# A change to a kernel

A Trainium2 kernel in Tile for eight cores. Each change is traced through the code before it is run; then its result is given, and at the end why.

## The inputs

From the reference program:

~~~python
kernel_name = 'mk_xattn_ffn_d1_seqx_r2_36c7b2'
~~~

The reference program's inputs, by name, type and shape, before any split over the cores:

~~~text
x: bfloat16 [32, 100, 512]
ctx_1024: bfloat16 [32, 722, 512]
L0_xattn_WQ: bfloat16 [512, 512]
L0_xattn_WK: bfloat16 [512, 512]
L0_xattn_WV: bfloat16 [512, 512]
L0_xattn_Wfc: bfloat16 [512, 512]
L0_xattn_bfc: bfloat16 [512]
L0_ffn_gate_w: bfloat16 [16, 512]
L0_ffn_Wg: bfloat16 [16, 1024, 512]
L0_ffn_Wu: bfloat16 [16, 1024, 512]
L0_ffn_Wd: bfloat16 [16, 512, 1024]
L0_ffn_Ws_g: bfloat16 [1024, 512]
L0_ffn_Ws_u: bfloat16 [1024, 512]
L0_ffn_Ws_d: bfloat16 [512, 1024]
~~~

## The kernel

This version passes the check below.

~~~python
import concourse.bass as bass
import concourse.tile as tile
from concourse import mybir
from concourse.masks import make_identity
from concourse.replica_groups import get_cc_xor_peer_info
BF = mybir.dt.bfloat16
F32 = mybir.dt.float32
ALU = mybir.AluOpType
ACT = mybir.ActivationFunctionType
AX = mybir.AxisListType.X
P = 128
NB = 4
T = 100
D = 512
DC = D // P
H = 16
DK = 32
E = 16
EL = 2
F = 1024
FC = F // P
CAP = 12
NT = NB * T
R = 8
SL = NB * CAP
NEG = -1e30
GROUP = [list(range(8))]
SEGS = [(0, 0, 0, 12, 0), (1, 0, 12, 4, 0), (1, 1, 0, 8, 4), (2, 1, 8, 8, 0), (2, 2, 0, 4, 8), (3, 2, 4, 12, 0)]
BLOCKS = {0: [0], 1: [0, 1], 2: [1, 2], 3: [2]}
def input_shard_spec():
    ax = ("core_a", "core_b", "hbm")
    return {
        "x": (ax, None, None),
        "ctx_1024": (ax, None, None),
        "L0_ffn_Wg": (ax, None, None),
        "L0_ffn_Wu": (ax, None, None),
        "L0_ffn_Wd": (ax, None, None),
    }
def kernel(tc, ins, outs):
    nc = tc.nc
    out = outs[0]
    x, ctx = ins["x"], ins["ctx_1024"]
    from contextlib import ExitStack
    es = ExitStack()
    with es:
        cp = es.enter_context(tc.tile_pool(name="const", bufs=1))
        wp = es.enter_context(tc.tile_pool(name="wts", bufs=1))
        ap = es.enter_context(tc.tile_pool(name="acts", bufs=1))
        sp = es.enter_context(tc.tile_pool(name="small", bufs=4))
        tp = es.enter_context(tc.tile_pool(name="tmp", bufs=3))
        att = ExitStack()
        aw = att.enter_context(tc.tile_pool(name="att", bufs=1))
        at = att.enter_context(tc.tile_pool(name="attmp", bufs=2))
        pp = es.enter_context(tc.tile_pool(name="ps", bufs=3, space=bass.MemoryType.PSUM))
        def ps(tag, shape, dt=F32):
            return pp.tile(shape, dt, name="ps_" + tag, tag=tag, bufs={"s": 2, "t": 2, "m": 2, "d": 2}[tag])
        xt = aw.tile([T, NB, D], BF, name="xt")
        ct = aw.tile([T, NB, D], BF, name="ct")
        bfc = cp.tile([T, D], BF, name="bfc")
        gw = cp.tile([E, D], BF, name="gw")
        nc.sync.dma_start(out=ct[:], in_=ctx[:, 0:T, :].rearrange("b t d -> t b d"))
        nc.scalar.dma_start(out=xt[:], in_=x[:, :, :].rearrange("b t d -> t b d"))
        def wload(name, src, rows, cols, wp=wp):
            t = wp.tile([P, cols // P, rows], BF, name=name)
            nc.sync.dma_start_transpose(out=t[:], in_=src)
            return t
        wk = wload("wk", ins["L0_xattn_WK"][:, :], D, D, aw)
        wq = wload("wq", ins["L0_xattn_WQ"][:, :], D, D, aw)
        wv = wload("wv", ins["L0_xattn_WV"][:, :], D, D, aw)
        nc.scalar.dma_start(out=bfc[:], in_=ins["L0_xattn_bfc"][:].unsqueeze(0).to_broadcast([T, D]))
        nc.scalar.dma_start(out=gw[:], in_=ins["L0_ffn_gate_w"][:, :])
        wfc = wload("wfc", ins["L0_xattn_Wfc"][:, :], D, D, aw)
        wsg = wload("wsg", ins["L0_ffn_Ws_g"][:, :], F, D)
        wsu = wload("wsu", ins["L0_ffn_Ws_u"][:, :], F, D)
        wsd = wload("wsd", ins["L0_ffn_Ws_d"][:, :], D, F)
        wg, wu, wd = [], [], []
        for e in range(EL):
            wg.append(wload("wg%d" % e, ins["L0_ffn_Wg"][e, :, :], F, D))
            wu.append(wload("wu%d" % e, ins["L0_ffn_Wu"][e, :, :], F, D))
        for e in range(EL):
            wd.append(wload("wd%d" % e, ins["L0_ffn_Wd"][e, :, :], D, F))
        zero = cp.tile([P, D], BF, name="zero")
        nc.vector.memset(zero[:].bitcast(F32), 0.0)
        ident = cp.tile([P, P], BF, name="ident")
        make_identity(nc, ident[:])
        mask = cp.tile([T, 4, T], BF, name="mask")
        nc.gpsimd.memset(mask[:], 0.0)
        nc.gpsimd.affine_select(out=mask[:], in_=mask[:], compare_op=ALU.is_ge, fill=NEG, base=0,
                                pattern=[[0, 4], [-1, T]], channel_multiplier=1)
        nhalf = cp.tile([T, NB], F32, name="nhalf")
        nc.vector.memset(nhalf[:], -0.5)
        onesP = cp.tile([P, T], F32, name="onesP")
        nc.vector.memset(onesP[:], 1.0)
        def stats(src, mv):
            st = sp.tile([T, 6], F32, name="st")
            nc.vector.bn_stats(st[:], src)
            nc.vector.bn_aggr(mv, st[:])
        def rstd_of(var, n):
            r = sp.tile([T, n], F32, name="rstd%d" % n)
            nc.vector.tensor_scalar(r[:], var, 1e-5, None, op0=ALU.add)
            nc.gpsimd.tensor_tensor(r[:], r[:], nhalf[:, :n], op=ALU.pow)
            return r
        man = ExitStack()
        man.enter_context(tc.manual_schedule(engines={mybir.EngineType.PE, mybir.EngineType.DVE, mybir.EngineType.Activation,
                                             mybir.EngineType.Pool}))
        kz = aw.tile([P, DC, 4, NT], BF, name="kz")
        for o in range(DC):
            (nc.vector if o < 2 else nc.gpsimd).memset(kz[:, o, :, :].bitcast(F32), 0.0)
        va = aw.tile([T, NB, H, DK + 1], BF, name="va")
        nc.gpsimd.memset(va[:, :, :, DK:DK + 1], 1.0)
        identf = cp.tile([P, P], F32, name="identf")
        make_identity(nc, identf[:])
        kT = aw.tile([P, DC, NT], BF, name="kT")
        qT = aw.tile([P, DC, NT], BF, name="qT")
        xT = aw.tile([P, DC, NT], BF, name="xT")
        cT = aw.tile([P, DC, NT], BF, name="cT")
        def warm(n, tag="s"):
            pz = ps(tag, [P, D])
            for _ in range(n):
                nc.tensor.matmul(pz[:], zero[:, 0:P], zero[:], start=True, stop=True)
        warm(7)
        for b in range(NB):
            pc = ps("t", [P, DC, T], BF)
            for c in range(DC):
                nc.tensor.transpose(pc[:, c, :], ct[:, b, c * P:(c + 1) * P], ident[:T, :T])
            nc.scalar.copy(cT[:, :, b * T:(b + 1) * T], pc[:])
        warm(2)
        mv1 = cp.tile([T, NB, 2], F32, name="mv1")
        rs1 = []
        def kz_copy(o):
            for i in range(4):
                s = slice(32 * i, 32 * i + 32)
                nc.vector.tensor_copy(kz[s, o, i, :], kT[s, o, :])
        def stats1(g):
            for b in (2 * g, 2 * g + 1):
                stats(xt[:, b, :], mv1[:, b, :])
            rs1.append(rstd_of(mv1[:, 2 * g:2 * g + 2, 1], 2))
        def norm1(b):
            xn = at.tile([T, D], BF, name="xn", bufs=4)
            nc.vector.tensor_scalar(xn[:], xt[:, b, :], mv1[:, b, 0:1], rs1[b // 2][:, b % 2:b % 2 + 1],
                                    op0=ALU.subtract, op1=ALU.mult)
            return xn
        def tr1(b, xn):
            px = ps("t", [P, DC, T], BF)
            for c in range(DC):
                nc.tensor.transpose(px[:, c, :], xn[:, c * P:(c + 1) * P], ident[:T, :T])
            nc.vector.tensor_copy(xT[:, :, b * T:(b + 1) * T], px[:])
        def st_v(b):
            pv = ps("d", [T, D])
            for c in range(DC):
                nc.tensor.matmul(pv[:], cT[:, c, b * T:(b + 1) * T], wv[:, c, :], start=c == 0, stop=c == DC - 1)
            nc.scalar.copy(va[:, b, :, 0:DK], pv[:].rearrange("p (h k) -> p h k", k=DK))
        stats1(0)
        stats1(1)
        for o in range(DC):
            pk = ps("m", [P, NT])
            for c in range(DC):
                nc.tensor.matmul(pk[:], wk[:, c, o * P:(o + 1) * P], cT[:, c, :], start=c == 0, stop=c == DC - 1)
            nc.scalar.copy(kT[:, o, :], pk[:])
        xn = [norm1(b) for b in range(NB)]
        for b in range(NB):
            tr1(b, xn[b])
        for o in range(DC):
            kz_copy(o)
        for o in range(DC):
            pq = ps("m", [P, NT])
            for c in range(DC):
                nc.tensor.matmul(pq[:], wq[:, c, o * P:(o + 1) * P], xT[:, c, :], start=c == 0, stop=c == DC - 1)
            nc.scalar.mul(qT[:, o, :], pq[:], DK ** -0.5)
        x1 = ap.tile([T, NB, D], F32, name="x1")
        for b in range(NB):
            nc.gpsimd.tensor_tensor(x1[:, b, :], xt[:, b, :], bfc[:], op=ALU.add)
        gwT = cp.tile([P, DC, E], F32, name="gwT")
        gsum = cp.tile([T, E], F32, name="gsum")
        ones = cp.tile([NB * E, T], F32, name="ones")
        nc.gpsimd.memset(ones[:], 1.0)
        jv = cp.tile([T, CAP], F32, name="jv")
        nc.gpsimd.iota(jv[:], pattern=[[1, CAP]], base=1, channel_multiplier=0, allow_small_or_imprecise_dtypes=True)
        wmat = ap.tile([T, NB, 2, EL, R, 16], BF, name="wmat")
        nc.gpsimd.memset(wmat[:].rearrange("p b k e r i -> p (b k e r i)").bitcast(F32), 0.0)
        hh = ap.tile([T, NB, D], BF, name="hh")
        hT = ap.tile([P, DC, NT], BF, name="hT")
        lg = ap.tile([T, NB, E], F32, name="lg")
        pex, pTs, yns, yTs, zs, rsb = {}, {}, {}, {}, {}, {}
        def st_a(b, o):
            bs = slice(b * T, (b + 1) * T)
            if o == 0:
                pex[b] = at.tile([T, H, T], BF, name="pex")
            s_ps = ps("s", [T, 4, T])
            nc.tensor.matmul(s_ps[:], ident[:T, :T], mask[:], start=True, stop=False)
            nc.tensor.matmul(s_ps[:], qT[:, o, bs], kz[:, o, :, bs], start=False, stop=True)
            nm = sp.tile([T, 4], F32, name="nm")
            nc.vector.tensor_reduce(nm[:], s_ps[:], axis=AX, op=ALU.max, negate=True)
            for i in range(4):
                nc.scalar.activation(pex[b][:, 4 * o + i, :], s_ps[:, i, :], ACT.Exp, bias=nm[:, i:i + 1])
        def st_b(b, g):
            if g == 0:
                pTs[b] = at.tile([T, H, T], BF, name="pT")
            pt = ps("t", [T, 8, T], BF)
            for h in range(8):
                nc.tensor.transpose(pt[:, h, :], pex[b][:, 8 * g + h, :], ident[:T, :T])
            nc.vector.tensor_copy(pTs[b][:, 8 * g:8 * g + 8, :], pt[:])
        def st_c(b, g):
            if g == 0:
                yns[b] = at.tile([T, H, DK], BF, name="yn")
            py = ps("m", [T, 8, DK + 1])
            for h in range(8):
                nc.tensor.matmul(py[:, h, :], pTs[b][:, 8 * g + h, :], va[:, b, 8 * g + h, :], start=True, stop=True)
            ri = sp.tile([T, 8], F32, name="ri")
            nc.vector.reciprocal(ri[:], py[:, :, DK])
            nc.vector.tensor_tensor(yns[b][:, 8 * g:8 * g + 8, :], py[:, :, 0:DK],
                                    ri[:].unsqueeze(2).to_broadcast([T, 8, DK]), op=ALU.mult)
        def st_d0(b):
            pyT = ps("d", [P, DC, T], BF)
            ynf = yns[b][:].rearrange("p h k -> p (h k)")
            for c in range(DC):
                nc.tensor.transpose(pyT[:, c, :], ynf[:, c * P:(c + 1) * P], ident[:T, :T])
            yTs[b] = at.tile([P, DC, T], BF, name="yT")
            nc.scalar.copy(yTs[b][:], pyT[:])
        def st_fc(b):
            pf = ps("d", [T, D])
            for c in range(DC):
                nc.tensor.matmul(pf[:], yTs[b][:, c, :], wfc[:, c, :], start=c == 0, stop=c == DC - 1)
            rsb[b] = pf
        def st_x1(b):
            nc.vector.tensor_tensor(x1[:, b, :], rsb[b][:], x1[:, b, :], op=ALU.add)
        def st_stat(b):
            mv = sp.tile([T, 2], F32, name="mv")
            stats(x1[:, b, :], mv[:])
            r = rstd_of(mv[:, 1:2], 1)
            rsb[b] = mv, r
        def st_ln(b):
            mv, r = rsb[b]
            nb = sp.tile([T, 1], F32, name="nb")
            nc.vector.scalar_tensor_tensor(nb[:], mv[:, 0:1], -1.0, r[:], op0=ALU.mult, op1=ALU.mult)
            nc.scalar.activation(hh[:, b, :], x1[:, b, :], ACT.Identity, bias=nb[:], scale=r[:])
            rsb[b] = r, nb
        def st_x1T(b):
            pxT = ps("d" if b < 1 else "s" if b < 3 else "t", [P, DC, T])
            for c in range(DC):
                nc.tensor.transpose(pxT[:, c, :], x1[:, b, c * P:(c + 1) * P], identf[:T, :T])
            zs[b] = at.tile([P, DC, T], F32, name="x1T", bufs=4)
            nc.scalar.copy(zs[b][:], pxT[:])
        def st_lg(b):
            pgl = ps("t", [T, E])
            for c in range(DC):
                nc.tensor.matmul(pgl[:], zs[b][:, c, :], gwT[:, c, :], start=c == 0, stop=c == DC - 1)
            r, nb = rsb[b]
            gm = sp.tile([T, E], F32, name="gm")
            nc.vector.tensor_scalar(gm[:], gsum[:], nb[:], None, op0=ALU.mult)
            nc.vector.scalar_tensor_tensor(lg[:, b, :], pgl[:], r[:], gm[:], op0=ALU.mult, op1=ALU.add)
        def st_hT(b):
            ph = ps("t", [P, DC, T], BF)
            for c in range(DC):
                nc.tensor.transpose(ph[:, c, :], hh[:, b, c * P:(c + 1) * P], ident[:T, :T])
            nc.scalar.copy(hT[:, :, b * T:(b + 1) * T], ph[:])
        def st_g():
            pg = ps("t", [P, DC, E], BF)
            for c in range(DC):
                nc.tensor.transpose(pg[:, c, :], gw[:, c * P:(c + 1) * P], ident[:E, :E])
            nc.vector.tensor_copy(gwT[:], pg[:])
            pg = ps("m", [T, E])
            for c in range(DC):
                nc.tensor.matmul(pg[:], onesP[:], gwT[:, c, :], start=c == 0, stop=c == DC - 1)
            nc.vector.tensor_copy(gsum[:], pg[:])
        hs = ap.tile([P, FC, NT], BF, name="hs")
        todo = [(pair, f) for pair in range(2) for f in range(FC)]
        pend_a, pend_d = [], []
        def up_pe(n):
            for _ in range(min(n, len(todo))):
                pair, f = todo.pop(0)
                ts = slice(pair * 2 * T, pair * 2 * T + 2 * T)
                fs = slice(f * P, (f + 1) * P)
                gu = ps("sm"[len(todo) % 2], [P, 2, 2 * T])
                for i, w in enumerate((wsg, wsu)):
                    for c in range(DC):
                        nc.tensor.matmul(gu[:, i, :], w[:, c, fs], hT[:, c, ts], start=c == 0, stop=c == DC - 1)
                pend_a.append((hs[:, f, ts], gu))
        def up_act(n):
            for _ in range(min(n, len(pend_a))):
                dst, gu = pend_a.pop(0)
                ga = tp.tile([P, 2 * T], BF, name="gs", bufs=6)
                nc.scalar.activation(ga[:], gu[:, 0, :], ACT.Gelu)
                pend_d.append((dst, ga, gu))
        def up_dve(n):
            for _ in range(min(n, len(pend_d))):
                dst, ga, gu = pend_d.pop(0)
                nc.vector.tensor_tensor(dst, ga[:], gu[:, 1, :], op=ALU.mult)
        def up(n):
            for _ in range(n):
                up_pe(1)
                up_act(1)
                up_dve(1)
        NU = 2 * NB
        def s_step(k):
            st_a(k // 2, 2 * (k % 2))
            st_a(k // 2, 2 * (k % 2) + 1)
        for k in range(NU - 1):
            s_step(k)
            if k < NB:
                st_v(k)
            if k == 0:
                st_g()
            b, odd = divmod(k, 2)
            if k >= 5 and odd:
                st_x1(b - 2)
            if k >= 2:
                st_c((k - 2) // 2, odd)
            if k >= 1:
                st_b((k - 1) // 2, (k - 1) % 2)
            if k >= 5 and odd:
                st_x1T(b - 2)
            if k >= 4 and not odd:
                st_fc(b - 2)
            if k >= 6 and not odd:
                st_stat(b - 3)
            if k >= 3 and odd:
                st_d0(b - 1)
        s_step(7)
        st_c(2, 1)
        st_b(3, 0)
        warm(3, "d")
        st_d0(2)
        st_c(3, 0)
        st_ln(0)
        st_b(3, 1)
        st_x1(1)
        st_fc(2)
        st_c(3, 1)
        st_x1T(1)
        st_hT(0)
        st_x1(2)
        st_d0(3)
        st_stat(1)
        st_x1T(2)
        st_stat(2)
        st_ln(1)
        st_fc(3)
        warm(2, "d")
        st_lg(0)
        st_hT(1)
        st_x1(3)
        st_stat(3)
        st_ln(2)
        up_pe(1)
        st_x1T(3)
        st_lg(1)
        up_pe(1)
        st_lg(2)
        st_hT(2)
        up_pe(1)
        st_ln(3)
        st_lg(3)
        up_pe(1)
        m = sp.tile([T, NB], F32, name="m")
        nc.vector.tensor_reduce(m[:], lg[:], axis=AX, op=ALU.max)
        nc.vector.tensor_tensor(lg[:], lg[:], m[:].unsqueeze(2).to_broadcast([T, NB, E]), op=ALU.subtract)
        ex = ap.tile([T, NB, E], F32, name="ex")
        nc.scalar.activation(ex[:], lg[:], ACT.Exp)
        st_hT(3)
        up_act(4)
        sm = sp.tile([T, NB], F32, name="sm")
        nc.vector.tensor_reduce(sm[:], ex[:], axis=AX, op=ALU.add)
        rs = sp.tile([T, NB], F32, name="rs")
        nc.vector.reciprocal(rs[:], sm[:])
        sc = ap.tile([T, NB, E], F32, name="sc")
        nc.vector.tensor_tensor(sc[:], ex[:], rs[:].unsqueeze(2).to_broadcast([T, NB, E]), op=ALU.mult)
        NE = NB * E
        pst = ps("d", [NE, T])
        nc.tensor.transpose(pst[:], sc[:].rearrange("p b e -> p (b e)"), identf[:T, :T])
        scT = ap.tile([NE, T], F32, name="scT")
        nc.vector.tensor_copy(scT[:], pst[:])
        m8a = sp.tile([NE, 8], F32, name="m8a")
        nc.vector.max(m8a[:], scT[:])
        sc2 = ap.tile([NE, T], F32, name="sc2")
        nc.vector.match_replace(sc2[:], m8a[:], scT[:], -1.0)
        up_dve(2)
        up_pe(2)
        up_act(2)
        m8b = sp.tile([NE, 8], F32, name="m8b")
        nc.vector.max(m8b[:], sc2[:])
        maskT = ap.tile([NE, T], F32, name="maskT")
        nc.vector.tensor_scalar(maskT[:], scT[:], m8b[:, 3:4], None, op0=ALU.is_ge)
        up_dve(1)
        posT = ap.tile([NE, T], F32, name="posT")
        nc.vector.tensor_tensor_scan(posT[:], ones[:], maskT[:], 0.0, op0=ALU.mult, op1=ALU.add)
        mposT = ap.tile([NE, T], BF, name="mposT")
        nc.vector.tensor_tensor(mposT[:], posT[:], maskT[:], op=ALU.mult)
        pmp = ps("d", [T, NE], BF)
        nc.tensor.transpose(pmp[:], mposT[:], ident[:NE, :NE])
        up_dve(2)
        up_pe(3)
        up_act(2)
        oh = ap.tile([T, NB, E, CAP], BF, name="oh")
        snd = ap.tile([P, R, EL, DC, NB, CAP], BF, name="snd")
        rcv = ap.tile([P, R, EL, DC, SL], BF, name="rcv")
        for b in range(NB):
            if b == 2:
                up_dve(1)
            nc.vector.tensor_tensor(oh[:, b, :, :], pmp[:, b * E:(b + 1) * E].unsqueeze(2).to_broadcast([T, E, CAP]),
                                    jv[:].unsqueeze(1).to_broadcast([T, E, CAP]), op=ALU.is_equal)
        for b in range(NB):
            for c2 in range(2):
                pd = ps("td"[c2], [P, 2, E * CAP])
                for c in range(2):
                    cc_ = 2 * c2 + c
                    nc.tensor.matmul(pd[:, c, :], hh[:, b, cc_ * P:(cc_ + 1) * P],
                                     oh[:, b, :, :].rearrange("p e j -> p (e j)"), start=True, stop=True)
                dst = snd[:, :, :, 2 * c2:2 * c2 + 2, b, :].rearrange("p s e c j -> p c (s e) j")
                src = pd[:].rearrange("p c (s j) -> p c s j", j=CAP)
                if c2:
                    nc.scalar.copy(dst, src)
                else:
                    nc.vector.tensor_copy(dst, src)
            up_dve(1)
            up_pe(1)
            up_act(1)
        att.close()
        fp = es.enter_context(tc.tile_pool(name="ffn", bufs=1))
        flat = rcv[:].rearrange("p r e c s -> p r (e c s)")
        with tc.collective(replica_groups=GROUP, shared_outs=[flat], sems=1) as cc:
            (sem0,) = cc.sems
            cc.remote_dma_broadcast_einops(flat, snd[:].rearrange("p r e c b j -> p r (e c b j)"),
                                           remote_sem=sem0, rearrange="R p S f -> S p R f")
            man.close()
            cc.wait_inc(sem0, 16, acquire=[rcv[:]])
        eos = [fp.tile([P, EL, D], BF, name="eos%d" % k) for k in range(3)]
        eor = [fp.tile([P, EL, D], BF, name="eor%d" % k) for k in range(3)]
        fin = [fp.tile([T, D], BF, name="fin%d" % b) for b in range(NB)]
        gat = [fp.tile([T, R, D], BF, name="gat%d" % b) for b in range(NB)]
        shared = [t[:] for t in eor] + [t[:] for t in gat]
        with tc.collective(replica_groups=GROUP, shared_outs=shared, sems=7) as cc:
            sem = list(cc.sems)
            wT = ap.tile([P, EL, 6, T], BF, name="wT")
            blk = {}
            n = 0
            for b in range(NB):
                for kk, k in enumerate(BLOCKS[b]):
                    blk[(b, k)] = n
                    n += 1
            for (b, k, i0, ni, j0) in SEGS:
                kk = BLOCKS[b].index(k)
                for e in range(EL):
                    nc.gpsimd.tensor_tensor(
                        wmat[:, b, kk, e, :, i0:i0 + ni],
                        oh[:, b, :, j0:j0 + ni].rearrange("p (r e) j -> p e r j", e=EL)[:, e, :, :],
                        sc[:, b, :].rearrange("p (r e) -> p e r", e=EL)[:, e, :].unsqueeze(2).to_broadcast([T, R, ni]),
                        op=ALU.mult)
            def ffn_up(wgt, wut, rhs_of, n, hdst, split):
                for f in range(FC):
                    fs = slice(f * P, (f + 1) * P)
                    g_ps, u_ps = ps("s", [P, n]), ps("m", [P, n])
                    for c in range(DC):
                        nc.tensor.matmul(g_ps[:], wgt[:, c, fs], rhs_of(c), start=c == 0, stop=c == DC - 1)
                    for c in range(DC):
                        nc.tensor.matmul(u_ps[:], wut[:, c, fs], rhs_of(c), start=c == 0, stop=c == DC - 1)
                    ga = tp.tile([P, NT], BF, name="ga")
                    nc.scalar.activation(ga[:, :n], g_ps[:], ACT.Gelu)
                    if split:
                        nc.vector.tensor_tensor(
                            hdst[:, f, :, :, :].rearrange("p k r i -> p r k i"),
                            ga[:, :n].rearrange("p (r k i) -> p r k i", r=R, k=3),
                            u_ps[:].rearrange("p (r k i) -> p r k i", r=R, k=3), op=ALU.mult)
                    else:
                        nc.vector.tensor_tensor(hdst[:, f, :], ga[:, :n], u_ps[:], op=ALU.mult)
            up_act(4)
            up_dve(4)
            up(2 * FC)
            for e in range(EL):
                pw = ps("t", [P, 6, T], BF)
                for (b, k), n in blk.items():
                    kk = BLOCKS[b].index(k)
                    nc.tensor.transpose(pw[:, n, :], wmat[:, b, kk, e, :, :].rearrange("p r i -> p (r i)"), ident[:T, :T])
                nc.vector.tensor_copy(wT[:, e, :, :], pw[:])
            def shared_down(b, po, stop):
                for f in range(FC):
                    nc.tensor.matmul(po[:], hs[:, f, b * T:(b + 1) * T], wsd[:, f, :], start=f == 0, stop=stop and f == FC - 1)
            for b in range(2):
                po = ps("t", [T, D])
                shared_down(b, po, True)
                nc.vector.tensor_tensor(x1[:, b, :], po[:], x1[:, b, :], op=ALU.add)
            he = [fp.tile([P, FC, 3, R, 16], BF, name="he%d" % e) for e in range(EL)]
            for e in range(EL):
                ffn_up(wg[e], wu[e], lambda c: rcv[:, :, e, c, :], R * SL, he[e], True)
            def expert_down(k):
                for e in range(EL):
                    pe2 = ps("t", [P, D])
                    for f in range(FC):
                        nc.tensor.matmul(pe2[:], he[e][:, f, k, :, :].rearrange("p r i -> p (r i)"), wd[e][:, f, :],
                                         start=f == 0, stop=f == FC - 1)
                    if e:
                        nc.scalar.copy(eos[k][:, e, :], pe2[:])
                    else:
                        nc.vector.tensor_copy(eos[k][:, e, :], pe2[:])
                cc.remote_dma_broadcast_einops(
                    eor[k][:].rearrange("p e d -> p (e d)"), eos[k][:].rearrange("p e d -> p (e d)"),
                    remote_sem=sem[k], rearrange="R (S p) f -> S (R p) f")
                cc.wait_inc(sem[k], 16, acquire=[eor[k][:]])
            ov = out.rearrange("(r b) t d -> b t r d", b=NB)
            pos = {}
            def combine(b):
                if b < 2:
                    pos[b] = ps("m", [T, D])
                last = (BLOCKS[b][-1], EL - 1)
                first = (BLOCKS[b][0], 0)
                for k in BLOCKS[b]:
                    for e in range(EL):
                        nc.tensor.matmul(pos[b][:], wT[:, e, blk[(b, k)], :], eor[k][:, e, :],
                                         start=b < 2 and (k, e) == first, stop=(k, e) == last)
                nc.vector.tensor_tensor(fin[b][:], pos[b][:], x1[:, b, :], op=ALU.add)
                peers = [get_cc_xor_peer_info(r, xor_bit=r) for r in range(1, R)]
                total = sum(bin(p.peer_dma_mask).count("1") for p in peers)
                for arm in tc.SwitchCoreId([mybir.EngineType.Pool, mybir.EngineType.SP], n=128):
                    r = arm.logical % R
                    if r:
                        peer = get_cc_xor_peer_info(arm.logical, xor_bit=r)
                        cc.remote_dma(gat[b][:, r, :], fin[b][:], remote_sem=sem[3 + b], pid=peer.peer_pid,
                                      routing_id=peer.peer_routing_id, dma_engine_mask=peer.peer_dma_mask)
                    else:
                        nc.sync.dma_start(out=ov[b][:, 0, :], in_=fin[b][:])
                        cc.wait_inc(sem[3 + b], total, acquire=[gat[b][:]])
                        nc.sync.dma_start(out=ov[b][:, 1:R, :], in_=gat[b][:, 1:R, :])
            expert_down(0)
            expert_down(1)
            combine(0)
            expert_down(2)
            combine(1)
            for b in (2, 3):
                pos[b] = ps("s", [T, D])
                shared_down(b, pos[b], False)
                combine(b)
~~~

## The check

Each version is built for the chip and then run in the instruction-level simulator with its race detector on. The run must end, and the outputs must be finite and agree with the reference within bounds. A version can fail by a data race, a semaphore race, a deadlock, NaN or inf, wrong values, a read of memory that it has not written, or a refusal by the build. The simulator fills memory that was never written with NaN and refuses most reads of bytes that still belong to an earlier tile. Tile gives a tile its slot at its first write; tiles of one tag take their slots in the order in which the code first writes them, while other ready work may be reordered; a deadlock over slots is found when the kernel is built.

## Change 1, to the kernel above

~~~diff
--- before.py
+++ after.py
@@ -58,8 +58,8 @@
         ct = aw.tile([T, NB, D], BF, name="ct")
         bfc = cp.tile([T, D], BF, name="bfc")
         gw = cp.tile([E, D], BF, name="gw")
-        nc.sync.dma_start(out=ct[:], in_=ctx[:, 0:T, :].rearrange("b t d -> t b d"))
-        nc.scalar.dma_start(out=xt[:], in_=x[:, :, :].rearrange("b t d -> t b d"))
+        nc.sync.dma_start(out=xt[:], in_=x[:, :, :].rearrange("b t d -> t b d"))
+        nc.scalar.dma_start(out=ct[:], in_=ctx[:, 0:T, :].rearrange("b t d -> t b d"))
         def wload(name, src, rows, cols, wp=wp):
             t = wp.tile([P, cols // P, rows], BF, name=name)
             nc.sync.dma_start_transpose(out=t[:], in_=src)
@@ -95,11 +95,9 @@
             st = sp.tile([T, 6], F32, name="st")
             nc.vector.bn_stats(st[:], src)
             nc.vector.bn_aggr(mv, st[:])
-        def rstd_of(var, n):
-            r = sp.tile([T, n], F32, name="rstd%d" % n)
-            nc.vector.tensor_scalar(r[:], var, 1e-5, None, op0=ALU.add)
-            nc.gpsimd.tensor_tensor(r[:], r[:], nhalf[:, :n], op=ALU.pow)
-            return r
+        def rstd_of(var, r, n):
+            nc.gpsimd.tensor_scalar(r, var, 1e-5, None, op0=ALU.add)
+            nc.gpsimd.tensor_tensor(r, r, nhalf[:, :n], op=ALU.pow)
         man = ExitStack()
         man.enter_context(tc.manual_schedule(engines={mybir.EngineType.PE, mybir.EngineType.DVE, mybir.EngineType.Activation,
                                              mybir.EngineType.Pool}))
@@ -134,7 +132,9 @@
         def stats1(g):
             for b in (2 * g, 2 * g + 1):
                 stats(xt[:, b, :], mv1[:, b, :])
-            rs1.append(rstd_of(mv1[:, 2 * g:2 * g + 2, 1], 2))
+            r = sp.tile([T, 2], F32, name="rstd2")
+            rstd_of(mv1[:, 2 * g:2 * g + 2, 1], r[:], 2)
+            rs1.append(r)
         def norm1(b):
             xn = at.tile([T, D], BF, name="xn", bufs=4)
             nc.vector.tensor_scalar(xn[:], xt[:, b, :], mv1[:, b, 0:1], rs1[b // 2][:, b % 2:b % 2 + 1],
@@ -224,17 +224,13 @@
             rsb[b] = pf
         def st_x1(b):
             nc.vector.tensor_tensor(x1[:, b, :], rsb[b][:], x1[:, b, :], op=ALU.add)
+        mv2 = cp.tile([T, NB, 2], F32, name="mv2")
+        r2 = cp.tile([T, NB], F32, name="r2")
         def st_stat(b):
-            mv = sp.tile([T, 2], F32, name="mv")
-            stats(x1[:, b, :], mv[:])
-            r = rstd_of(mv[:, 1:2], 1)
-            rsb[b] = mv, r
-        def st_ln(b):
-            mv, r = rsb[b]
-            nb = sp.tile([T, 1], F32, name="nb")
-            nc.vector.scalar_tensor_tensor(nb[:], mv[:, 0:1], -1.0, r[:], op0=ALU.mult, op1=ALU.mult)
-            nc.scalar.activation(hh[:, b, :], x1[:, b, :], ACT.Identity, bias=nb[:], scale=r[:])
-            rsb[b] = r, nb
+            stats(x1[:, b, :], mv2[:, b, :])
+            rstd_of(mv2[:, b, 1:2], r2[:, b:b + 1], 1)
+            nc.gpsimd.tensor_scalar(hh[:, b, :], x1[:, b, :], mv2[:, b, 0:1], r2[:, b:b + 1],
+                                    op0=ALU.subtract, op1=ALU.mult)
         def st_x1T(b):
             pxT = ps("d" if b < 1 else "s" if b < 3 else "t", [P, DC, T])
             for c in range(DC):
@@ -242,13 +238,12 @@
             zs[b] = at.tile([P, DC, T], F32, name="x1T", bufs=4)
             nc.scalar.copy(zs[b][:], pxT[:])
         def st_lg(b):
-            pgl = ps("t", [T, E])
+            pgl = ps("d", [T, E])
             for c in range(DC):
                 nc.tensor.matmul(pgl[:], zs[b][:, c, :], gwT[:, c, :], start=c == 0, stop=c == DC - 1)
-            r, nb = rsb[b]
-            gm = sp.tile([T, E], F32, name="gm")
-            nc.vector.tensor_scalar(gm[:], gsum[:], nb[:], None, op0=ALU.mult)
-            nc.vector.scalar_tensor_tensor(lg[:, b, :], pgl[:], r[:], gm[:], op0=ALU.mult, op1=ALU.add)
+            rsb[b] = pgl
+        def st_lgd(b):
+            nc.vector.scalar_tensor_tensor(lg[:, b, :], gsum[:], mv2[:, b, 0:1], rsb[b][:], op0=ALU.mult, op1=ALU.subtract)
         def st_hT(b):
             ph = ps("t", [P, DC, T], BF)
             for c in range(DC):
@@ -264,18 +259,21 @@
                 nc.tensor.matmul(pg[:], onesP[:], gwT[:, c, :], start=c == 0, stop=c == DC - 1)
             nc.vector.tensor_copy(gsum[:], pg[:])
         hs = ap.tile([P, FC, NT], BF, name="hs")
-        todo = [(pair, f) for pair in range(2) for f in range(FC)]
-        pend_a, pend_d = [], []
+        todo = [(pair, f, i) for pair in range(2) for f in range(FC) for i in range(2)]
+        pend_a, pend_d, cur = [], [], {}
         def up_pe(n):
             for _ in range(min(n, len(todo))):
-                pair, f = todo.pop(0)
+                pair, f, i = todo.pop(0)
                 ts = slice(pair * 2 * T, pair * 2 * T + 2 * T)
                 fs = slice(f * P, (f + 1) * P)
-                gu = ps("sm"[len(todo) % 2], [P, 2, 2 * T])
-                for i, w in enumerate((wsg, wsu)):
-                    for c in range(DC):
-                        nc.tensor.matmul(gu[:, i, :], w[:, c, fs], hT[:, c, ts], start=c == 0, stop=c == DC - 1)
-                pend_a.append((hs[:, f, ts], gu))
+                if i == 0:
+                    cur[0] = ps("sm"[f % 2], [P, 2, 2 * T])
+                gu = cur[0]
+                w = (wsg, wsu)[i]
+                for c in range(DC):
+                    nc.tensor.matmul(gu[:, i, :], w[:, c, fs], hT[:, c, ts], start=c == 0, stop=c == DC - 1)
+                if i:
+                    pend_a.append((hs[:, f, ts], gu))
         def up_act(n):
             for _ in range(min(n, len(pend_a))):
                 dst, gu = pend_a.pop(0)
@@ -286,9 +284,16 @@
             for _ in range(min(n, len(pend_d))):
                 dst, ga, gu = pend_d.pop(0)
                 nc.vector.tensor_tensor(dst, ga[:], gu[:, 1, :], op=ALU.mult)
+        def up_pool(n):
+            for _ in range(min(n, len(pend_a))):
+                up_act(1)
+                dst, ga, gu = pend_d.pop(0)
+                ub = tp.tile([P, 2 * T], BF, name="ub", bufs=6)
+                nc.scalar.copy(ub[:], gu[:, 1, :])
+                nc.gpsimd.tensor_tensor(dst, ga[:], ub[:], op=ALU.mult)
         def up(n):
             for _ in range(n):
-                up_pe(1)
+                up_pe(2)
                 up_act(1)
                 up_dve(1)
         NU = 2 * NB
@@ -310,55 +315,48 @@
                 st_b((k - 1) // 2, (k - 1) % 2)
             if k >= 5 and odd:
                 st_x1T(b - 2)
+                st_stat(b - 2)
             if k >= 4 and not odd:
                 st_fc(b - 2)
-            if k >= 6 and not odd:
-                st_stat(b - 3)
             if k >= 3 and odd:
                 st_d0(b - 1)
         s_step(7)
         st_c(2, 1)
         st_b(3, 0)
-        warm(3, "d")
+        st_hT(0)
+        st_lg(0)
+        st_x1(1)
         st_d0(2)
         st_c(3, 0)
-        st_ln(0)
         st_b(3, 1)
-        st_x1(1)
         st_fc(2)
+        st_x1T(1)
+        st_x1(2)
         st_c(3, 1)
-        st_x1T(1)
-        st_hT(0)
-        st_x1(2)
-        st_d0(3)
         st_stat(1)
         st_x1T(2)
         st_stat(2)
-        st_ln(1)
+        st_d0(3)
+        st_lg(1)
         st_fc(3)
-        warm(2, "d")
-        st_lg(0)
-        st_hT(1)
         st_x1(3)
         st_stat(3)
-        st_ln(2)
-        up_pe(1)
+        st_lg(2)
         st_x1T(3)
-        st_lg(1)
-        up_pe(1)
-        st_lg(2)
+        st_hT(1)
         st_hT(2)
-        up_pe(1)
-        st_ln(3)
         st_lg(3)
-        up_pe(1)
+        for b in range(NB):
+            st_lgd(b)
+        nc.vector.tensor_tensor(lg[:], lg[:], r2[:].unsqueeze(2).to_broadcast([T, NB, E]), op=ALU.mult)
         m = sp.tile([T, NB], F32, name="m")
-        nc.vector.tensor_reduce(m[:], lg[:], axis=AX, op=ALU.max)
+        nc.vector.tensor_reduce(m[:], lg[:], axis=AX, op=ALU.min)
         nc.vector.tensor_tensor(lg[:], lg[:], m[:].unsqueeze(2).to_broadcast([T, NB, E]), op=ALU.subtract)
         ex = ap.tile([T, NB, E], F32, name="ex")
-        nc.scalar.activation(ex[:], lg[:], ACT.Exp)
+        nc.scalar.activation(ex[:], lg[:], ACT.Exp, scale=-1.0)
+        up_pe(2)
         st_hT(3)
-        up_act(4)
+        up_pe(3)
         sm = sp.tile([T, NB], F32, name="sm")
         nc.vector.tensor_reduce(sm[:], ex[:], axis=AX, op=ALU.add)
         rs = sp.tile([T, NB], F32, name="rs")
@@ -366,7 +364,7 @@
         sc = ap.tile([T, NB, E], F32, name="sc")
         nc.vector.tensor_tensor(sc[:], ex[:], rs[:].unsqueeze(2).to_broadcast([T, NB, E]), op=ALU.mult)
         NE = NB * E
-        pst = ps("d", [NE, T])
+        pst = ps("t", [NE, T])
         nc.tensor.transpose(pst[:], sc[:].rearrange("p b e -> p (b e)"), identf[:T, :T])
         scT = ap.tile([NE, T], F32, name="scT")
         nc.vector.tensor_copy(scT[:], pst[:])
@@ -374,29 +372,26 @@
         nc.vector.max(m8a[:], scT[:])
         sc2 = ap.tile([NE, T], F32, name="sc2")
         nc.vector.match_replace(sc2[:], m8a[:], scT[:], -1.0)
-        up_dve(2)
+        up_pe(3)
+        up_pool(4)
         up_pe(2)
-        up_act(2)
+        up_pool(1)
         m8b = sp.tile([NE, 8], F32, name="m8b")
         nc.vector.max(m8b[:], sc2[:])
         maskT = ap.tile([NE, T], F32, name="maskT")
         nc.vector.tensor_scalar(maskT[:], scT[:], m8b[:, 3:4], None, op0=ALU.is_ge)
-        up_dve(1)
         posT = ap.tile([NE, T], F32, name="posT")
         nc.vector.tensor_tensor_scan(posT[:], ones[:], maskT[:], 0.0, op0=ALU.mult, op1=ALU.add)
         mposT = ap.tile([NE, T], BF, name="mposT")
         nc.vector.tensor_tensor(mposT[:], posT[:], maskT[:], op=ALU.mult)
-        pmp = ps("d", [T, NE], BF)
+        pmp = ps("t", [T, NE], BF)
         nc.tensor.transpose(pmp[:], mposT[:], ident[:NE, :NE])
-        up_dve(2)
-        up_pe(3)
-        up_act(2)
+        up_pe(2)
+        up_pool(1)
         oh = ap.tile([T, NB, E, CAP], BF, name="oh")
         snd = ap.tile([P, R, EL, DC, NB, CAP], BF, name="snd")
         rcv = ap.tile([P, R, EL, DC, SL], BF, name="rcv")
         for b in range(NB):
-            if b == 2:
-                up_dve(1)
             nc.vector.tensor_tensor(oh[:, b, :, :], pmp[:, b * E:(b + 1) * E].unsqueeze(2).to_broadcast([T, E, CAP]),
                                     jv[:].unsqueeze(1).to_broadcast([T, E, CAP]), op=ALU.is_equal)
         for b in range(NB):
@@ -408,13 +403,12 @@
                                      oh[:, b, :, :].rearrange("p e j -> p (e j)"), start=True, stop=True)
                 dst = snd[:, :, :, 2 * c2:2 * c2 + 2, b, :].rearrange("p s e c j -> p c (s e) j")
                 src = pd[:].rearrange("p c (s j) -> p c s j", j=CAP)
-                if c2:
+                if c2 or b == 3:
                     nc.scalar.copy(dst, src)
                 else:
                     nc.vector.tensor_copy(dst, src)
-            up_dve(1)
             up_pe(1)
-            up_act(1)
+        up_pool(2)
         att.close()
         fp = es.enter_context(tc.tile_pool(name="ffn", bufs=1))
         flat = rcv[:].rearrange("p r e c s -> p r (e c s)")
@@ -426,10 +420,12 @@
             cc.wait_inc(sem0, 16, acquire=[rcv[:]])
         eos = [fp.tile([P, EL, D], BF, name="eos%d" % k) for k in range(3)]
         eor = [fp.tile([P, EL, D], BF, name="eor%d" % k) for k in range(3)]
-        fin = [fp.tile([T, D], BF, name="fin%d" % b) for b in range(NB)]
-        gat = [fp.tile([T, R, D], BF, name="gat%d" % b) for b in range(NB)]
+        fin = [fp.tile([T, D], BF, name="fin%d" % b) for b in range(NB - 1)]
+        fin += [fp.tile([T, D // 2], BF, name="fin3%d" % h) for h in range(2)]
+        gat = [fp.tile([T, R, D], BF, name="gat%d" % b) for b in range(NB - 1)]
+        gat += [fp.tile([T, R, D // 2], BF, name="gat3%d" % h) for h in range(2)]
         shared = [t[:] for t in eor] + [t[:] for t in gat]
-        with tc.collective(replica_groups=GROUP, shared_outs=shared, sems=7) as cc:
+        with tc.collective(replica_groups=GROUP, shared_outs=shared, sems=8) as cc:
             sem = list(cc.sems)
             wT = ap.tile([P, EL, 6, T], BF, name="wT")
             blk = {}
@@ -466,18 +462,20 @@
             up_act(4)
             up_dve(4)
             up(2 * FC)
+            assert not todo and not pend_a and not pend_d
             for e in range(EL):
                 pw = ps("t", [P, 6, T], BF)
                 for (b, k), n in blk.items():
                     kk = BLOCKS[b].index(k)
                     nc.tensor.transpose(pw[:, n, :], wmat[:, b, kk, e, :, :].rearrange("p r i -> p (r i)"), ident[:T, :T])
                 nc.vector.tensor_copy(wT[:, e, :, :], pw[:])
-            def shared_down(b, po, stop):
+            def shared_down(b, po, cols):
                 for f in range(FC):
-                    nc.tensor.matmul(po[:], hs[:, f, b * T:(b + 1) * T], wsd[:, f, :], start=f == 0, stop=stop and f == FC - 1)
+                    nc.tensor.matmul(po[:, cols], hs[:, f, b * T:(b + 1) * T], wsd[:, f, cols], start=f == 0,
+                                     stop=b < 2 and f == FC - 1)
             for b in range(2):
                 po = ps("t", [T, D])
-                shared_down(b, po, True)
+                shared_down(b, po, slice(0, D))
                 nc.vector.tensor_tensor(x1[:, b, :], po[:], x1[:, b, :], op=ALU.add)
             he = [fp.tile([P, FC, 3, R, 16], BF, name="he%d" % e) for e in range(EL)]
             for e in range(EL):
@@ -498,34 +496,39 @@
                 cc.wait_inc(sem[k], 16, acquire=[eor[k][:]])
             ov = out.rearrange("(r b) t d -> b t r d", b=NB)
             pos = {}
-            def combine(b):
+            def combine(b, q, cols):
                 if b < 2:
                     pos[b] = ps("m", [T, D])
                 last = (BLOCKS[b][-1], EL - 1)
                 first = (BLOCKS[b][0], 0)
                 for k in BLOCKS[b]:
                     for e in range(EL):
-                        nc.tensor.matmul(pos[b][:], wT[:, e, blk[(b, k)], :], eor[k][:, e, :],
+                        nc.tensor.matmul(pos[b][:, cols], wT[:, e, blk[(b, k)], :], eor[k][:, e, cols],
                                          start=b < 2 and (k, e) == first, stop=(k, e) == last)
-                nc.vector.tensor_tensor(fin[b][:], pos[b][:], x1[:, b, :], op=ALU.add)
+                nc.vector.tensor_tensor(fin[q][:], pos[b][:, cols], x1[:, b, cols], op=ALU.add)
                 peers = [get_cc_xor_peer_info(r, xor_bit=r) for r in range(1, R)]
                 total = sum(bin(p.peer_dma_mask).count("1") for p in peers)
                 for arm in tc.SwitchCoreId([mybir.EngineType.Pool, mybir.EngineType.SP], n=128):
                     r = arm.logical % R
                     if r:
                         peer = get_cc_xor_peer_info(arm.logical, xor_bit=r)
-                        cc.remote_dma(gat[b][:, r, :], fin[b][:], remote_sem=sem[3 + b], pid=peer.peer_pid,
+                        cc.remote_dma(gat[q][:, r, :], fin[q][:], remote_sem=sem[3 + q], pid=peer.peer_pid,
                                       routing_id=peer.peer_routing_id, dma_engine_mask=peer.peer_dma_mask)
                     else:
-                        nc.sync.dma_start(out=ov[b][:, 0, :], in_=fin[b][:])
-                        cc.wait_inc(sem[3 + b], total, acquire=[gat[b][:]])
-                        nc.sync.dma_start(out=ov[b][:, 1:R, :], in_=gat[b][:, 1:R, :])
+                        nc.sync.dma_start(out=ov[b][:, 0, cols], in_=fin[q][:])
+                        cc.wait_inc(sem[3 + q], total, acquire=[gat[q][:]])
+                        nc.sync.dma_start(out=ov[b][:, 1:R, cols], in_=gat[q][:, 1:R, :])
+            full = slice(0, D)
             expert_down(0)
             expert_down(1)
-            combine(0)
+            combine(0, 0, full)
             expert_down(2)
-            combine(1)
-            for b in (2, 3):
-                pos[b] = ps("s", [T, D])
-                shared_down(b, pos[b], False)
-                combine(b)
+            combine(1, 1, full)
+            pos[2] = ps("s", [T, D])
+            shared_down(2, pos[2], full)
+            combine(2, 2, full)
+            for h in range(2):
+                cols = slice(h * D // 2, (h + 1) * D // 2)
+                pos[3] = ps("s", [T, D])
+                shared_down(3, pos[3], cols)
+                combine(3, 3 + h, cols)
~~~

### Trace

**Step 1. The hunks, in order.**
1. The `xt` and `ct` loads swap queues (sync, scalar).
2. `rstd_of` now writes a given slice, with both ops on gpsimd.
3. `stats1` allocates `rstd2` itself.
4. New const tiles `mv2` [T,NB,2] and `r2` [T,NB]. `st_stat` also writes `hh` on gpsimd, and `st_ln` is gone.
5. `st_lg` takes PSUM tag "d" (was "t") and only runs matmuls. New `st_lgd` does the DVE read.
6. `todo` becomes 32 half items, and `cur[0]` carries `gu` between halves.
7. New `up_pool`, with tag `ub`, bufs=6. `up` uses `up_pe(2)`.
8. The tail between `s_step(7)` and the softmax is reordered. The four `st_lgd` come after `st_lg(3)`, followed by a multiply by `r2`, a min, and Exp with scale -1.
9. `pst` and `pmp` move to tag "t", and the `up_*` calls change.
10. For b == 3 both `snd` copies are on ACT.
11. `fin` and `gat` have five entries, and there are 8 semaphores.
12. `shared_down` and `combine` take column slices, and batch 3 runs in halves.

**Step 2. Queues, statistics and `hh`.**
Does a reader miss its writer? `xt` and `ct` keep their names and shapes, so only the issuing engine differs. `rs1.append(r)` still supplies `rs1[b // 2]`. In `st_stat`, `bn_aggr` writes `mv2[:, b, :]`, Pool writes `r2[:, b:b + 1]`, then Pool reads both with `x1[:, b, :]` and writes `hh[:, b, :]`. All of these are SBUF, so the Trainium skill's ban on GpSimd touching PSUM is respected. In the loop, `st_stat(b - 2)` runs only at k=5 (b=2), that is `st_stat(0)`, after `st_x1(0)`. Batches 1, 2 and 3 follow their `st_x1` in the tail. Each `st_hT(b)` is written after its `st_stat(b)`. This closes.

**Step 3. Signs of the logits.**
`st_lgd` gives `gsum*mean - pgl`, and the multiply by `r2` makes this the negative of the old logit. `ALU.min` then picks the negative of the maximum, the subtraction gives max minus logit, and `scale=-1.0` restores logit minus max. The values agree.

**Step 4. Half items.**
The `up_pe` calls before the exchange take 2+3+3+2+2 = 12, plus one for each b, which makes 16. That is eight f blocks, all of pair 0. Up to `up_pool(4)`, eight halves fill f=0..3 in s, m, s, m, exactly two slots per tag. The fifth block's "s" slot is freed by the ACT reads of f=0, which wait only on PE work already written. `up_pool` takes 4+1+1+2 = 8 blocks. Then `up(2 * FC)` consumes the remaining 16 halves, so the assert holds. The second half's `start` clears bits in the bank where the first half lies, but that group has finished and its data is not cleared. Pool reads `ub` and `ga`, both SBUF. No fault here.

**Step 5. Tag "d" slots.**
`ps` gives "d" two buffers. `pgl = ps("d", [T, E])` is now stored by `rsb[b] = pgl`, and its only reader is `nc.vector.scalar_tensor_tensor(lg[:, b, :], gsum[:], mv2[:, b, 0:1], rsb[b][:], ...)` in `st_lgd`. The loop `for b in range(NB): st_lgd(b)` stands after `st_lg(3)`. Four `pgl` tiles are therefore written before the first reader in code order. Can two slots carry that, along with `pyT` and `pf`? The "d" first writes run as follows.
- k=6: `st_fc(1)` writes pf1, call it slot A. Its reader is `st_x1(1)`.
- `st_lg(0)`: pgl0 takes slot B once earlier tiles are read. It is held until `st_lgd(0)`.
- `st_x1(1)` reads pf1, and A is free.
- `st_d0(2)`: pyT2 in A, freed by its ACT copy.
- `st_fc(2)`: pf2 in A, freed by `st_x1(2)`, which DVE meets next.
- `st_d0(3)`: pyT3 in A, freed by its ACT copy.
- `st_lg(1)`: pgl1 in A, held until `st_lgd(1)`.
- `st_fc(3)`: pf3 needs a "d" slot, while A holds pgl1 and B holds pgl0.

**Step 6. Who could release a slot for pf3?**
B is released only by `st_lgd(0)` and A only by `st_lgd(1)`, both on DVE. DVE's written order at that point is: `st_x1(3)`, the statistics of `st_stat(3)`, then `st_lgd(0)`, `st_lgd(1)`. `st_x1(3)` reads `rsb[3][:]`, which is pf3. So pf3 waits for a slot, the slot waits for `st_lgd(0)`, `st_lgd(0)` stands behind `st_x1(3)` on DVE, and `st_x1(3)` waits for pf3. The circle is closed.

**Step 7. Could DVE take `st_lgd(0)` early?**
Its data would permit it: pgl0, `gsum` and `mv2[:, 0]` are ready. However, the section lies inside `tc.manual_schedule(engines={... PE, ... DVE, ... Activation, ... Pool})`, and `man.close()` comes only at the broadcast. The name and the hand-interleaved code point to program order on DVE. The scheduler's own text is not printed, so this remains the one doubt. PE cannot help either: pgl2 and pgl3 come after pf3 in the tag's order. The old code read pgl at once inside `st_lg`, so no "t" slot stayed held across other tiles.

**Step 8. Other tags.**
"t" now has `pst`, `pmp`, `st_hT` and x1T of batch 3. Each is read by ACT or DVE soon after, with no reader behind a later tile of that tag. "s" has x1T of batches 1 and 2, copied by ACT at once.

**Step 9. The end of the kernel.**
`sem[3 + q]` reaches index 7, within `sems=8`. Entries 0..2 of `gat` are full width and 3..4 are [T,R,256], matching `ov[b][:, 1:R, cols]`. `shared_down(3, pos[3], cols)` starts with `start=f == 0` on a fresh "s" tile for each half, and `combine` adds to the same columns without `start`. Each half waits on its own semaphore. Nothing fails here.

**Step 10. Weighing.**
The arithmetic, the new Pool operands and the split output hold up. The cycle over tag "d" between `st_fc(3)`, `st_x1(3)` and `st_lgd(0)` does not depend on timing under the written DVE order, and a slot deadlock is found when the kernel is built. The forecast is a deadlock reported at the build. The version would escape it only if DVE may hoist `st_lgd` ahead of `st_x1(3)`.

Verdict before the run: it deadlocks (chance of passing: 10 in 100).

### Result

The version was refused by the build.

~~~text
ValueError: Not enough space for pool "attmp" with 26.3125 kb per partition, max_allocated=0 in MemoryType.SB. There was 24.71875 kb per partition left
Pool allocated at kernel.py:60
~~~

## Trying a fix

The build stops at pool "attmp". Its tags xn 4096, pex 6400, pT 6400, yn 2048, yT 1600 and x1T 6400 sum to 26944 bytes, the 26.3125 kb asked; 24.71875 kb, 25312 bytes, is left. Short: 1632 bytes. The earlier pool "tmp" took them: the new `ub` line holds six buffers of 400 bytes beside six of `gs`. Each `up_pool` or `up` round consumes its `gs` immediately, so three buffers of each suffice, returning at least 2400 bytes; shrinking "attmp" would cut attention's buffers instead. The same overcommitment of slots stands in PSUM: steps 5 and 6 show `pgl` of batches 0 and 1 filling "d" before `st_fc(3)`, because `st_lgd` comes late. The read must directly follow each `st_lg` matmul group.

~~~diff
--- before.py
+++ after.py
@@ -242,7 +242,5 @@
             for c in range(DC):
                 nc.tensor.matmul(pgl[:], zs[b][:, c, :], gwT[:, c, :], start=c == 0, stop=c == DC - 1)
-            rsb[b] = pgl
-        def st_lgd(b):
-            nc.vector.scalar_tensor_tensor(lg[:, b, :], gsum[:], mv2[:, b, 0:1], rsb[b][:], op0=ALU.mult, op1=ALU.subtract)
+            nc.vector.scalar_tensor_tensor(lg[:, b, :], gsum[:], mv2[:, b, 0:1], pgl[:], op0=ALU.mult, op1=ALU.subtract)
         def st_hT(b):
             ph = ps("t", [P, DC, T], BF)
@@ -278,5 +276,5 @@
             for _ in range(min(n, len(pend_a))):
                 dst, gu = pend_a.pop(0)
-                ga = tp.tile([P, 2 * T], BF, name="gs", bufs=6)
+                ga = tp.tile([P, 2 * T], BF, name="gs", bufs=3)
                 nc.scalar.activation(ga[:], gu[:, 0, :], ACT.Gelu)
                 pend_d.append((dst, ga, gu))
@@ -289,5 +287,5 @@
                 up_act(1)
                 dst, ga, gu = pend_d.pop(0)
-                ub = tp.tile([P, 2 * T], BF, name="ub", bufs=6)
+                ub = tp.tile([P, 2 * T], BF, name="ub", bufs=3)
                 nc.scalar.copy(ub[:], gu[:, 1, :])
                 nc.gpsimd.tensor_tensor(dst, ga[:], ub[:], op=ALU.mult)
@@ -347,6 +345,4 @@
         st_hT(2)
         st_lg(3)
-        for b in range(NB):
-            st_lgd(b)
         nc.vector.tensor_tensor(lg[:], lg[:], r2[:].unsqueeze(2).to_broadcast([T, NB, E]), op=ALU.mult)
         m = sp.tile([T, NB], F32, name="m")
~~~

At least 27712 bytes are then left for the 26944 of "attmp", and the "ffn" pool opens only after "att" and "attmp" close. Three buffers of `gs` and `ub` cannot close a cycle, since each is read before the next is written in code order. Every `pgl` is now read before the next "d" tile, so `st_fc(3)` finds a slot. The remaining risk is a fault in the Pool instructions or the split exchange that the refused build never reached. Chance of passing: 84 in 100.

The patched version passed the check.

The run confirms that the patched pools fit and that the build and check go through; it was not run on a chip. The patch cures the space fault. It gives up depth: three `gs` and three `ub` buffers instead of six. `ub` alone at `bufs=1` would return 2000 bytes or more (not run). The `st_lgd` hunks are not proven alone, and "must directly follow" is too strong: reading `pgl` of batch 0 or 1 before `st_x1(3)` frees a slot for `st_fc(3)`.

## Why change 1 failed

The rule comes from the message: a pool that asks for more than the pools already open leave is refused. Before the change `tp` held no `ub`. Padded to 32 bytes, `ub` takes 2496, `mv2` and `r2` add 64, and the removed small tags `mv`, `rstd1`, `nb` and `gm` give back 640. The net growth is 1920, so by this count the passing kernel had 288 bytes to spare.

On a chip. The build refuses this version, so no program exists and nothing reaches a chip.

The trace in hindsight. No step formed a space sum. Step 1 listed `ub`, `bufs=6`, and step 4 closed the hunk with "No fault here" after checking the item counts, the PSUM slots, the `start` bits and the engines. It never asked whether 2.4 KiB more would fit.

The printed shapes allow the total: about 187520 bytes outside `attmp` (`wts` 73728, `att` 54400, `acts` 44864, `tmp` 7392, `const` 5984, `small` 1152), plus 26944, gives 214464. The Trainium skill's SBUF page puts usable space at about 208 KiB, or 212992. This count is over by 1472; the message's figures put the shortfall at 1632, which leaves 160 bytes unaccounted for.

The cycle over tag "d" in steps 5 to 7 was not what the build reported, so step 10's forecast and the verdict of a deadlock named the wrong fault. It was never run by itself, and its premise about DVE order is unconfirmed. The patched version does not have it: each `pgl` is read inside its own `st_lg`, so no two of them are held ahead of `st_fc(3)`.

To carry over. When a change adds a tag with several `bufs` to a kernel whose pools nearly fill SBUF, add up every pool open at once, padded, against the usable bytes before tracing order. A plausible slot cycle does not excuse skipping that sum.
